# A change to a kernel

A Trainium2 kernel in Tile for eight cores. Each change is traced through the code before it is run; then its result is given, and at the end why.

## The inputs

From the reference program:

~~~python
kernel_name = 'mk_cond_resid_d2_seqx_r2_6e4bb0'
_drawn_inputs = setup_float32
def setup_float32(seed: int=0):
    np.random.seed(seed)
    _w = jnp.asarray
    def _rec_inputs():
        import jax
        import jax.numpy as jnp
        _rk = jax.random.key(0)
        x = -1.528e-05 + 0.9999 * jax.random.normal(jax.random.fold_in(_rk, 1), (128, 128, 512), jnp.float32)
        _lenS = 128 - jax.random.randint(jax.random.fold_in(_rk, 7), (128,), 0, max(1, 128 // 4) + 1, jnp.int32)
        _lenS2 = 128 - jax.random.randint(jax.random.fold_in(_rk, 8), (128,), 0, max(1, 128 // 4) + 1, jnp.int32)
        cond_1024 = -0.00608245 + 1.00131 * jax.random.normal(jax.random.fold_in(_rk, 11), (128, 512), jnp.float32)
        return (x, cond_1024)
    x, cond_1024 = _rec_inputs()
    def _L0_cond_setup():
        import jax, jax.numpy as jnp
        import numpy as np
        LATENT = 512
        key = jax.random.key(0)
        k1, k2, k3, k4 = jax.random.split(key, 4)
        B, T, D = (64, 256, LATENT)
        h_t = jax.random.normal(k1, (B, D), dtype=jnp.float32)
        z = jax.random.normal(k2, (B, T, D), dtype=jnp.float32)
        bound = 1.0 / np.sqrt(2 * D)
        W = jax.random.uniform(k3, (D, 2 * D), minval=-bound, maxval=bound, dtype=jnp.float32)
        b = jax.random.uniform(k4, (D,), minval=-bound, maxval=bound, dtype=jnp.float32)
        alpha = jnp.full((D,), 0.1, dtype=jnp.float32)
        return {'h_t': h_t, 'z': z, 'W': W, 'b': b, 'alpha': alpha}
    _L0_cond_all = _L0_cond_setup()
    _L0_cond_in = {k: v for k, v in _L0_cond_all.items() if k in ('W', 'b', 'alpha')}
    del _L0_cond_all
    def _L1_cond_setup():
        import jax, jax.numpy as jnp
        import numpy as np
        N, T, D, H = (64, 256, 512, 512)
        key = jax.random.key(0)
        k1, k2, k3, k4 = jax.random.split(key, 4)
        x = jax.random.normal(k1, (N, T, D), dtype=jnp.float32)
        h0 = jax.random.normal(k2, (N, H), dtype=jnp.float32)
        Wx = jax.random.normal(k3, (D, H), dtype=jnp.float32) / jnp.sqrt(jnp.float32(D))
        Wh = jax.random.normal(k4, (H, H), dtype=jnp.float32) / jnp.sqrt(jnp.float32(H))
        b = jnp.zeros((H,), dtype=jnp.float32)
        return {'x': x, 'h0': h0, 'Wx': Wx, 'Wh': Wh, 'b': b}
    _L1_cond_all = _L1_cond_setup()
    _L1_cond_in = {k: v for k, v in _L1_cond_all.items() if k in ('Wx', 'Wh', 'b')}
    del _L1_cond_all
    return {'x': x, 'cond_1024': cond_1024, 'L0_cond_W': _L0_cond_in['W'], 'L0_cond_b': _L0_cond_in['b'], 'L0_cond_alpha': _L0_cond_in['alpha'], 'L1_cond_Wx': _L1_cond_in['Wx'], 'L1_cond_Wh': _L1_cond_in['Wh'], 'L1_cond_b': _L1_cond_in['b']}
def setup_float32(seed=0):
    import zlib
    import numpy as np
    out = dict(_drawn_inputs(seed))
    spreads = {'L0_cond_alpha': (0.10000000149011612, 0.6), 'L1_cond_b': (0.0, 0.1)}
    factors = {'L0_cond_b': 26.719}
    for name, (base, spread) in spreads.items():
        noise = np.random.default_rng([zlib.crc32(name.encode()), seed]).standard_normal(out[name].shape)
        drawn = base * np.exp(spread * noise) if base else spread * noise
        out[name] = jnp.asarray(drawn.astype(out[name].dtype))
    for name, factor in factors.items():
        out[name] = (out[name] * factor).astype(out[name].dtype)
    return out
def setup_inputs():
    return {k: jnp.asarray(v).astype(jnp.bfloat16) for k, v in setup_float32(0).items()}
~~~

## The kernel

This version passes the check below.

~~~python
from concourse import bass, mybir
F32 = mybir.dt.float32
BF = mybir.dt.bfloat16
ACTF = mybir.ActivationFunctionType
ALU = mybir.AluOpType
ENG = mybir.EngineType
T = 128
NB = 16
D = 512
B = 16
LAG = 5
def input_shard_spec():
    return {
        "x": (("core_a", "core_b", "hbm"), None, None),
        "cond_1024": (("core_a", "core_b", "hbm"), None),
    }
def kernel(tc, ins, outs):
    nc = tc.nc
    out = outs[0]
    x = ins["x"]
    pe, act, dve, pool, sp = nc.tensor, nc.scalar, nc.vector, nc.gpsimd, nc.sync
    pid = nc.sync.partition_id()
    is0 = pid == 0
    from contextlib import ExitStack
    es = ExitStack()
    with es:
        cst = es.enter_context(tc.tile_pool(name="cst", bufs=1))
        recvp = es.enter_context(tc.tile_pool(name="recvp", bufs=1))
        ring = es.enter_context(tc.tile_pool(name="ring", bufs=1))
        psum = es.enter_context(tc.tile_pool(name="psum", bufs=1, space=bass.MemoryType.PSUM))
        ident = cst.tile([128, 128], BF, name="ident")
        wT = cst.tile([128, 8, 512], BF, name="wT")
        wx = cst.tile([128, 4, 512], BF, name="wx")
        wh = cst.tile([128, 4, 512], BF, name="wh")
        wnat = [cst.tile([128, 1024], BF, name=f"wnat{o}") for o in range(4)]
        zeros = cst.tile([128, 512], BF, name="zeros")
        condn = cst.tile([16, 512], BF, name="condn")
        small = cst.tile([12, 128], BF, name="small")
        cols = cst.tile([128, 12], F32, name="cols")
        leak = cst.tile([128, 4, 16], F32, name="leak")
        b1rep = cst.tile([128, 2, 4, 16], BF, name="b1rep")
        b0rep = cst.tile([128, 4, 8, 16], BF, name="b0rep")
        warm = cst.tile([128, 8], F32, name="warm")
        hinit = cst.tile([128, 4, 16], BF, name="hinit")
        GRP = ((0, 1), (1, 3), (3, 4))
        sg = [cst.tile([128, 16 * (b - a), 2], F32, name=f"sg{a}") for a, b in GRP]
        recv = [recvp.tile([128, 8, 512], BF, name=f"recv{j}") for j in range(NB)]
        def ptile(shape, dt, tag, bufs=1):
            return psum.tile(shape, dt, name=tag, tag=tag, bufs=bufs)
        def rtile(shape, dt, tag, bufs):
            return ring.tile(shape, dt, name=tag, tag=tag, bufs=bufs)
        u1 = ptile([128, 4, 8, 1, 16], F32, "u1")
        u2 = [ptile([128, 8, 2, 16], F32, f"u2{r}") for r in range(2)]
        u3 = ptile([128, 4, 8, 1, 16], F32, "u3")
        def u_blk(g, j):
            if g == 1:
                return u2[j % 2]
            return (u1, u2, u3)[g][:, j % 4]
        def u_m(m, j):
            g, mm = ((0, 0), (1, 0), (1, 1), (2, 0))[m]
            return u_blk(g, j)[:, :, mm, :]
        xs_t = {}
        def load_x(j, eng=None):
            t = rtile([128, 512], BF, "xs", 4)
            (eng or sp).dma_start(out=t[:], in_=x[:, 8 * j:8 * j + 8, :].rearrange("b t d -> t b d"))
            xs_t[j] = t
        w_t, xT_t, ZL_t, H0_t, X1_t, H1_t, YT_t, Y_t = ({} for _ in range(8))
        tt = ptile([128, 2, 4, 128], BF, "tt")
        def in_transpose(j, c):
            if c == 0:
                xT_t[j] = rtile([128, 4, 8, 16], BF, "xT", 4)
            pe.transpose(tt[:, 0, c, :], xs_t[j][:, 128 * c:128 * c + 128], ident[:])
        def in_evac(j, c, n=1):
            dve.tensor_copy(xT_t[j][:, c:c + n].rearrange("p c t b -> p c (t b)"), tt[:, 0, c:c + n, :])
        def zfill(j, c):
            if c == 0:
                ZL_t[j] = rtile([128, 8, 4, 16, 2], F32, "ZL", 3)
            pool.tensor_copy(ZL_t[j][:, :, c, :, 0], xT_t[j][:, c, :, :])
        def ubias(j, m, eng=None):
            (dve.tensor_copy if eng is None else eng.copy)(u_m(m, j), b0rep[:, m])
        def proj0(j, m, k):
            pe.matmul(u_m(m, j), wT[:, 4 + k, 128 * m:128 * m + 128], xT_t[j][:, k],
                      start=False, stop=False, skip_group_check=True)
        def wbias(q, h):
            if h == 0 and q not in w_t:
                w_t[q] = ptile([128, 4, 4, 16], F32, "w", 2)
            s = slice(2 * h, 2 * h + 2)
            dve.tensor_copy(w_t[q][:, s], b1rep[:])
        def proj1(q, m, k):
            j, h = divmod(q, 2)
            pe.matmul(w_t[q][:, :, m, :], wx[:, k, 128 * m:128 * m + 128],
                      X1_t[j][:, k, 4 * h:4 * h + 4, :],
                      start=False, stop=False, skip_group_check=True)
        def h0_prev(t, k):
            if t == 0:
                return hinit[:, k, :]
            j, i = divmod(t - 1, 8)
            return H0_t[j][:, k, i, :]
        def h1_prev(t, k):
            if t == 0:
                return hinit[:, k, :]
            j, i = divmod(t - 1, 8)
            return H1_t[j][:, k, i, :]
        def hl(t):
            j, i = divmod(t, 8)
            src = hinit[:] if t == 0 else H0_t[(t - 1) // 8][:, :, (t - 1) % 8, :]
            dve.tensor_tensor(ZL_t[j][:, i, :, :, 1], src, leak[:], ALU.mult)
        def mm0(t, k, m):
            j, i = divmod(t, 8)
            pe.matmul(u_m(m, j)[:, i, :], wT[:, k, 128 * m:128 * m + 128], h0_prev(t, k),
                      start=False, stop=False, skip_group_check=True)
        PH1 = [(0, 0), (0, 1), (0, 2), (0, 3)]
        PH2 = [(1, 0), (2, 0), (1, 1), (2, 1)]
        PH3 = [(3, 0), (3, 1), (1, 2), (2, 2), (3, 2), (1, 3), (2, 3), (3, 3)]
        v3 = None
        def l0_sig(t):
            j, i = divmod(t, 8)
            for g, (a, b) in enumerate(GRP):
                act.activation(sg[g][:, :, 1], u_blk(g, j)[:, i].rearrange("p c b -> p (c b)"), ACTF.Sigmoid)
        def l0_scan(t, vt):
            j, i = divmod(t, 8)
            for g, (a, b) in enumerate(GRP):
                dve.tensor_tensor_scan(vt[g][:].rearrange("p n w -> p (n w)"),
                                       sg[g][:].rearrange("p n w -> p (n w)"),
                                       ZL_t[j][:, i, a:b].rearrange("p c b w -> p (c b w)"),
                                       0.0, ALU.mult, ALU.add)
        def l0_tanh(t, vt):
            j, i = divmod(t, 8)
            if i == 0:
                H0_t[j] = rtile([128, 4, 8, 16], BF, "H0", 3)
            for g, (a, b) in enumerate(GRP):
                act.activation(H0_t[j][:, a:b, i, :], vt[g][:, :, 1].rearrange("p (c b) -> p c b", c=b - a), ACTF.Tanh)
        def x1add(a, b):
            j, i = divmod(a, 8)
            if i == 0:
                X1_t[j] = rtile([128, 4, 8, 16], BF, "X1", 4)
            s = slice(i, i + b - a)
            pool.tensor_tensor(X1_t[j][:, :, s, :], xT_t[j][:, :, s, :], H0_t[j][:, :, s, :], ALU.add)
        def mm1(t, m, k):
            q, i = divmod(t, 4)
            pe.matmul(w_t[q][:, i, m, :], wh[:, k, 128 * m:128 * m + 128], h1_prev(t, k),
                      start=False, stop=False, skip_group_check=True)
        def l1_act(t):
            q, i = divmod(t, 4)
            j, i8 = divmod(t, 8)
            if i8 == 0:
                H1_t[j] = rtile([128, 4, 8, 16], BF, "H1", 3)
            act.activation(H1_t[j][:, :, i8, :], w_t[q][:, i, :, :], ACTF.Tanh)
        def ysum(a, b):
            j, i = divmod(a, 8)
            if i == 0:
                YT_t[j] = rtile([128, 4, 8, 16], BF, "YT", 3)
            s = slice(i, i + b - a)
            pool.tensor_tensor(YT_t[j][:, :, s, :], X1_t[j][:, :, s, :], H1_t[j][:, :, s, :], ALU.add)
        def out_pe(j, c):
            if c == 0:
                Y_t[j] = rtile([128, 512], BF, "Y", 3)
            pe.transpose(tt[:, 1, c, :], YT_t[j][:, c].rearrange("p t b -> p (t b)"), ident[:])
        def out_evac(j, c):
            dve.tensor_copy(Y_t[j][:, 128 * c:128 * c + 128], tt[:, 1, c, :])
        cc = es.enter_context(tc.collective(replica_groups=[list(range(8))], shared_outs=[r[:] for r in recv], sems=NB))
        def send(j):
            inc = cc.remote_dma_broadcast_einops(recv[j][:], Y_t[j][:], remote_sem=cc.sems[j], repeat="R p f -> S p R f")
            cc.wait_inc(cc.sems[j], inc, acquire=[recv[j][:]])
        def store(j):
            for r in range(8):
                sp.dma_start(out=out[16 * r:16 * r + 16, 8 * j:8 * j + 8, :].rearrange("b t d -> t b d"),
                             in_=recv[j][:, r, :], cond=is0)
        def zero_bank(tile, n=1, w=512):
            for _ in range(n):
                pe.matmul(tile, zeros[:, 0:128], zeros[:, 0:w], start=True, stop=False, skip_group_check=True)
        W = ins["L0_cond_W"]
        with tc.manual_schedule(engines={ENG.PE, ENG.Activation, ENG.DVE, ENG.Pool}):
            sp.dma_start(out=wnat[0][:], in_=W[0:128, :])
            act.dma_start(out=wnat[1][:], in_=W[128:256, :])
            load_x(0)
            act.dma_start(out=wnat[2][:], in_=W[256:384, :])
            sp.dma_start(out=small[0:4, :], in_=ins["L0_cond_b"][:].rearrange("(c p) -> c p", c=4))
            act.dma_start(out=condn[:], in_=ins["cond_1024"][:, :])
            sp.dma_start(out=wnat[3][:], in_=W[384:512, :])
            dve.memset(zeros[:], 0.0)
            dve.memset(ident[:], 1.0)
            pool.affine_select(out=ident[:], in_=ident[:], pattern=[[-1, 128]], compare_op=ALU.is_equal,
                               fill=0.0, base=0, channel_multiplier=1)
            act.activation(warm[:], zeros[:, 0:8], ACTF.Sigmoid)
            sp.dma_start(out=small[4:8, :], in_=ins["L0_cond_alpha"][:].rearrange("(c p) -> c p", c=4))
            sp.dma_start(out=small[8:12, :], in_=ins["L1_cond_b"][:].rearrange("(c p) -> c p", c=4))
            load_x(1)
            sp.dma_start(out=wx[:], in_=ins["L1_cond_Wx"][:, :].rearrange("(k p) o -> p k o", p=128))
            load_x(2)
            sp.dma_start(out=wh[:], in_=ins["L1_cond_Wh"][:, :].rearrange("(k p) o -> p k o", p=128))
            for g in range(3):
                dve.memset(sg[g][:], 0.0)
            for u in (u1, u3):
                zero_bank(u[:].rearrange("p r t c b -> p (r t c b)"), 2)
            for u in u2:
                zero_bank(u[:].rearrange("p t c b -> p (t c b)"), 1, 256)
            ptag = ["w", "w", "v3"]
            def wtr(o, hf):
                n = 2 * o + 1 - hf
                tag = ptag[n % 3]
                pt = ptile([128, 2, 4, 128], BF, tag, 2 if tag == "w" else 1)
                for kk in range(4):
                    pe.transpose(pt[:, 0, kk, :], wnat[o][:, 128 * (4 * hf + kk):128 * (4 * hf + kk) + 128], ident[:])
                (dve.tensor_copy if hf else act.copy)(wT[:, 4 * hf:4 * hf + 4, 128 * o:128 * o + 128], pt[:, 0])
            def pr(m):
                for k in range(4):
                    proj0(0, m, k)
            wtr(0, 1)
            wtr(0, 0)
            wtr(1, 1)
            for c in range(4):
                in_transpose(0, c)
            in_evac(0, 0, 4)
            for c in range(4):
                zfill(0, c)
            wtr(1, 0)
            pc = tt[:].rearrange("p a c n -> p a (c n)")
            for c in range(4):
                pe.transpose(pc[:, 1, 16 * c:16 * c + 16], condn[:, 128 * c:128 * c + 128], ident[:16, :16])
            pe.transpose(pc[:, 1, 64:76], small[:], ident[:12, :12])
            dve.tensor_copy(hinit[:].rearrange("p c b -> p (c b)"), pc[:, 1, 0:64])
            dve.tensor_copy(cols[:], pc[:, 1, 64:76])
            dve.tensor_copy(b0rep[:].rearrange("p m t b -> p m (t b)"), cols[:, 0:4].unsqueeze(2).to_broadcast([128, 4, 128]))
            for m in range(4):
                ubias(0, m, act)
            dve.tensor_scalar(leak[:], cols[:, 4:8].unsqueeze(2).to_broadcast([128, 4, 16]), -1.0, 1.0, ALU.mult, ALU.add)
            wtr(2, 1)
            wtr(2, 0)
            pr(0)
            pr(1)
            hl(0)
            wtr(3, 1)
            wtr(3, 0)
            pr(2)
            pr(3)
            dve.tensor_copy(b1rep[:], cols[:, 8:12].unsqueeze(1).unsqueeze(3).to_broadcast([128, 2, 4, 16]))
            for q in (0, 1):
                w_t[q] = ptile([128, 4, 4, 16], F32, "w", 2)
                zero_bank(w_t[q][:].rearrange("p t m b -> p (t m b)"), 1, 256)
            dz_f32 = u1[:].rearrange("p r t c b -> p (r t c b)")[:, 384:512]
            for t in range(T + 24):
                j, i = divmod(t, 8)
                i4 = t % 4
                if i == 0 and j + 3 < NB:
                    load_x(j + 3)
                if i4 == 3 and t < T:
                    x1add(t - 3, t)
                late = [(0, 3)] if i == 7 else []
                ev = []
                if t < T:
                    for km in PH1:
                        if km not in late:
                            mm0(t, *km)
                c = i // 2
                if t < 2:
                    for cc_ in (2 * t, 2 * t + 1):
                        in_transpose(1, cc_)
                    ev.append(lambda t=t: in_evac(1, 2 * t, 2))
                elif j == 0 and i in (2, 3, 4, 5):
                    in_transpose(2, i - 2)
                    ev.append(lambda i=i: in_evac(2, i - 2))
                elif j > 0 and i % 2 == 0 and j + 2 < NB:
                    in_transpose(j + 2, c)
                    ev.append(lambda j=j, c=c: in_evac(j + 2, c))
                if i % 2 == 1 and j >= 2 and j - 2 < NB:
                    out_pe(j - 2, c)
                    ev.append(lambda j=j, c=c: out_evac(j - 2, c))
                if i4 in (2, 3):
                    q = t // 4
                    if q < T // 4:
                        ev.append(lambda q=q, h=i4 - 2: wbias(q, h))
                if t < T:
                    for km in PH2 + PH3 + late:
                        mm0(t, *km)
                    v3 = ptile([128, 16, 2], F32, "v3")
                    vt = [rtile([128, 16, 2], F32, "v1", 1), rtile([128, 32, 2], F32, "v2", 1), v3]
                    l0_sig(t)
                    if j + 1 < NB and i in (1, 2, 5):
                        ubias(j + 1, (1, 2, 5).index(i), act)
                    l0_scan(t, vt)
                    l0_tanh(t, vt)
                    if j + 1 < NB and i == 6:
                        ubias(j + 1, 3, act)
                    if ev:
                        ev.pop(0)()
                    if t + 1 < T:
                        hl(t + 1)
                for e in ev:
                    e()
                if t > 0 and i4 == 0 and t <= T:
                    x1add(t - 1, t)
                la, lb = [], []
                s = t - LAG
                if 0 <= s < T:
                    la = [lambda m=m, k=k: mm1(s, m, k) for m in range(4) for k in range(4)]
                if i4 in (0, 1):
                    q = t // 4 - 1
                    if 0 <= q < T // 4:
                        lb = [lambda m=m, k=k: proj1(q, m, k) for m in (2 * i4, 2 * i4 + 1) for k in range(4)]
                elif j + 1 < NB:
                    m = (2, 3, 6, 7).index(i)
                    lb = [lambda k=k: proj0(j + 1, m, k) for k in range(4)]
                if t < 17:
                    need = 1216 - 256 - 16 * len(la) - (64 if i4 in (0, 1) else 128) * len(lb)
                    need -= 256 if t < 2 else 128 if (t < 6 or t % 2 == 0) else 0
                    while need > 0:
                        n = min(need, 128)
                        lb.append(lambda n=n: pe.matmul(dz_f32[:, 0:n], zeros[:, 0:128], zeros[:, 0:n], start=False, stop=False,
                                                        skip_group_check=True))
                        need -= n
                head = 6 if i4 == 0 else 0
                for f in la[:head]:
                    f()
                la = la[head:]
                na, nb = len(la), len(lb)
                ia = 0
                for ib in range(nb):
                    upto = (ib * na) // nb
                    for f in la[ia:upto]:
                        f()
                    ia = max(ia, upto)
                    lb[ib]()
                for f in la[ia:]:
                    f()
                if 0 <= s < T:
                    l1_act(s)
                if j + 1 < NB and i4 in (0, 2):
                    zfill(j + 1, i // 2)
                q = t // 4 - 2
                if 0 <= q < T // 4 and i4 in (1, 3):
                    a = 4 * q + (0 if i4 == 1 else 2)
                    ysum(a, a + 2)
                if i == 7 and j >= 2 and j - 2 < NB:
                    send(j - 2)
                    store(j - 2)
~~~

## The check

Each version is built for the chip and then run in the instruction-level simulator with its race detector on. The run must end, and the outputs must be finite and agree with the reference within bounds. A version can fail by a data race, a semaphore race, a deadlock, NaN or inf, wrong values, a read of memory that it has not written, or a refusal by the build. The simulator fills memory that was never written with NaN and refuses most reads of bytes that still belong to an earlier tile. Tile gives a tile its slot at its first write; tiles of one tag take their slots in the order in which the code first writes them, while other ready work may be reordered; a deadlock over slots is found when the kernel is built.

## Change 1, to the kernel above

~~~diff
--- before.py
+++ after.py
@@ -64,7 +64,7 @@
             t = rtile([128, 512], BF, "xs", 4)
             (eng or sp).dma_start(out=t[:], in_=x[:, 8 * j:8 * j + 8, :].rearrange("b t d -> t b d"))
             xs_t[j] = t
-        w_t, xT_t, ZL_t, H0_t, X1_t, H1_t, YT_t, Y_t = ({} for _ in range(8))
+        wf_t, w_t, xT_t, ZL_t, H0_t, X1_t, H1_t, YT_t, Y_t = ({} for _ in range(9))
         tt = ptile([128, 2, 4, 128], BF, "tt")
         def in_transpose(j, c):
             if c == 0:
@@ -83,7 +83,8 @@
                       start=False, stop=False, skip_group_check=True)
         def wbias(q, h):
             if h == 0 and q not in w_t:
-                w_t[q] = ptile([128, 4, 4, 16], F32, "w", 2)
+                wf_t[q] = ptile([128, 2, 4, 4, 16], F32, "w", 2)
+                w_t[q] = wf_t[q][:, 0]
             s = slice(2 * h, 2 * h + 2)
             dve.tensor_copy(w_t[q][:, s], b1rep[:])
         def proj1(q, m, k):
@@ -236,9 +237,9 @@
             pr(3)
             dve.tensor_copy(b1rep[:], cols[:, 8:12].unsqueeze(1).unsqueeze(3).to_broadcast([128, 2, 4, 16]))
             for q in (0, 1):
-                w_t[q] = ptile([128, 4, 4, 16], F32, "w", 2)
-                zero_bank(w_t[q][:].rearrange("p t m b -> p (t m b)"), 1, 256)
-            dz_f32 = u1[:].rearrange("p r t c b -> p (r t c b)")[:, 384:512]
+                wf_t[q] = ptile([128, 2, 4, 4, 16], F32, "w", 2)
+                w_t[q] = wf_t[q][:, 0]
+                zero_bank(wf_t[q][:].rearrange("p a t m b -> p (a t m b)"))
             for t in range(T + 24):
                 j, i = divmod(t, 8)
                 i4 = t % 4
@@ -304,12 +305,13 @@
                 if t < 17:
                     need = 1216 - 256 - 16 * len(la) - (64 if i4 in (0, 1) else 128) * len(lb)
                     need -= 256 if t < 2 else 128 if (t < 6 or t % 2 == 0) else 0
+                    dz = wf_t[1 if t < LAG else (t - LAG) // 4][:, 1].rearrange("p t m b -> p (t m b)")
                     while need > 0:
                         n = min(need, 128)
-                        lb.append(lambda n=n: pe.matmul(dz_f32[:, 0:n], zeros[:, 0:128], zeros[:, 0:n], start=False, stop=False,
+                        lb.append(lambda n=n, dz=dz: pe.matmul(dz[:, 0:n], zeros[:, 0:128], zeros[:, 0:n], start=False, stop=False,
                                                         skip_group_check=True))
                         need -= n
-                head = 6 if i4 == 0 else 0
+                head = 6 if i4 == 0 else 9 if i == 2 else 13 if i == 7 else 0
                 for f in la[:head]:
                     f()
                 la = la[head:]
~~~

### Trace

1. The diff, in order.
   - The dict line adds `wf_t`, so nine names are bound from `range(9)`.
   - `wbias` allocates `wf_t[q]` as [128, 2, 4, 4, 16] F32 under tag "w" (2 slots); `w_t[q]` becomes its half 0.
   - The loop for q = 0, 1 allocates the same shape, and `zero_bank` now covers 512 columns. `dz_f32`, a view of `u1` columns 384:512, is removed.
   - In the filler block, `dz` is half 1 of `wf_t[1 if t < LAG else (t - LAG) // 4]`, bound into the lambda.
   - `head` gains 9 at i == 2 and 13 at i == 7.

2. PSUM space. The old "w" tile had 4·4·16 = 256 fp32, or 1024 bytes, padded to a bank. The new one has 512 fp32, or 2048 bytes, exactly one bank. `wtr` already puts [128, 2, 4, 128] BF = 2048 bytes under the same tag. The banks are u1, u20, u21, u3, tt, w×2 and v3, eight in all, as before. No growth.

3. Shapes and operands. `wf_t[q][:, 0]` is [128, 4, 4, 16], and `w_t[q][:, s]`, `[:, :, m, :]` and `[:, i, m, :]` index it as before. Slicing a slice also occurs in `u_blk` followed by `[:, :, mm, :]`, with the same rank arithmetic. `zero_bank` receives a [128, 512] output and `zeros[:, 0:512]`; `zeros` is [128, 512], and the Trainium skill's PSUM page permits 512 fp32 columns per matmul, one bank. `dz` is [128, 256], with n at most 128. All legal.

4. Name lookup: does `wf_t[...]` always exist? For t = 0..4 the index is 1; for t = 5..8 it is 0; for 9..12 it is 1; for 13..16 it is 2. Tiles 0 and 1 exist before the loop. Tile 2 is created by `wbias(2, 0)`, queued in `ev` at t = 10 (i4 = 2, q = 2) and run in that trip. No KeyError at t = 13.

5. Could a filler touch a tile whose slot has already been handed on? Tile 2 takes tile 0's slot at its first write, t = 10. Tile 0's last uses are `mm1(3)`, its fillers and `l1_act(3)`, at t = 8. Tile 3 is first written at t = 14 and takes tile 1's slot; tile 1's last uses are at t = 12. Releases precede reuse in code order, so no slot cycle appears.

6. Same-bank traffic between engines: PE fills half 1 while ACT reads half 0 in `l1_act(s)`. At t = 9, s = 4 and the fillers go to tile 1, which `l1_act(4)` reads. Likewise `wbias(1, 0)` on DVE at t = 6 writes tile 1 while the t = 6 fillers go to tile 0. Both halves belong to one tile in one bank, and Tile orders any same-bank pair of engines within a tensor. A filler at t = 10 therefore waits for `l1_act(4)`, issued in trip 9, which waits only on earlier PE work. This costs time but forms no cycle.

7. The `head` expression. At i == 2, nine `mm1` calls go first; at i == 7, thirteen. `la` holds 16 entries or none, and slicing an empty list is harmless. The remainder is spread over `lb`, and the tail loop runs `la[ia:]`. Each `mm1(s)` with s at least 1 needs `l1_act(s - 1)`, issued one trip before, and `w_t[q]` filled by `wbias`. For s = 5 at t = 10, q = 1, and both its bias halves were written at t = 6 and 7. Only the order of sums changes, which is no correctness matter.

8. Written bits in half 0 for q ≥ 2. The Trainium skill's PSUM page says DVE writes neither set nor clear the bits, and a matmul without the first flag adds where the bit is set. `zero_bank` sets all 512 columns with start=True on both slots after the last `wtr` transpose there. Nothing later uses start=True on those banks, so bias plus products still accumulate.

9. Half 1: who writes it before each filler? For tiles 0 and 1, the 512-column `zero_bank` does, under the same tile name. Covered for t = 0..12.

10. Tile 2 at t = 13: does a filler run, and who has written its half 1? Here i4 = 1, s = 8, `la` = 16, `lb` = 8 (`proj1`, q = 2). need = 1216 − 256 − 256 − 512 = 192, with nothing subtracted because t is odd and at least 6. Two fillers run, n = 128 then n = 64.
    The only writes to tile 2 before that are `wbias(2, 0)` and `wbias(2, 1)` at t = 10 and 11, covering `w_t[2][:, 0:2]` and `[:, 2:4]`, all in half 0, plus the `proj1` matmuls, also half 0. No line writes half 1 of tile 2.

11. Is the filler a pure write there? It is issued with `start=False`, and by step 8 the columns' bits are set from the earlier `zero_bank`. The PSUM rule makes that an add onto the stored element, hence a read-modify-write. Those bytes were last written under tile 0: zeros from `zero_bank` and zero-valued fillers at t = 5..8. Numerically 0 + 0 = 0, and no instruction reads half 1 afterwards, so outputs would be unharmed on silicon. The check, however, refuses most reads of bytes that still belong to an earlier tile. The add at t = 13 is the first access to half 1 of tile 2, and it consumes tile 0's bytes.

12. Could `wbias` have claimed the whole tile? It stores [128, 2, 4, 16] slices, 128 columns each, so two calls cover columns 0..255. Columns 256..511 remain tile 0's. The old filler target, `u1`, was never reallocated and was zeroed entirely; moving the target to a rotating tile is what opens the gap.

13. Weighing. Space, shapes, lookups, slot order, bank sharing and the `head` change all close. What remains is the t = 13 filler into the unwritten half of tile 2, certain on every schedule because no write exists at all. The doubt is whether the accumulate side of a matmul counts as a read in that check; if it does not, the zeros are harmless and the version passes. The forecast is a refused read of another tile's bytes.

Verdict before the run: it reads memory that it has not written, or goes out of bounds (chance of passing: 35 in 100).

### Result

The version read memory that it had not written, or went out of bounds.

~~~text
concourse.bass_interp.WorkerFailure: Worker process crashed during simulation: 1 (exit code 1), 2 (exit code 1), 3 (exit code 1), 4 (exit code 1), 5 (exit code 1), 6 (exit code 1), 7 (exit code 1), 8 (exit code 1)
Worker 1 raised RuntimeError: Attempt to read data for psum tensor w_809 (id: 27) accessed memory that's potentially conflicting with
- w_273 (line 49, id: 14)
(The other workers' errors are in this exception's `raised`, and on stderr.)
~~~

## Trying a fix

Steps 10 to 12 found it: the t = 13 filler adds into half 1 of tile 2, likely `w_809`, whose bytes still belong to tile 0, likely `w_273`. Fillers at t = 13 to 16 need that half written first; `wbias(2, 0)` can do so. No later tile takes fillers.

~~~diff
--- before.py
+++ after.py
@@ -86,4 +86,6 @@
                 wf_t[q] = ptile([128, 2, 4, 4, 16], F32, "w", 2)
                 w_t[q] = wf_t[q][:, 0]
+            if q == 2 and h == 0:
+                dve.memset(wf_t[q][:, 1], 0.0)
             s = slice(2 * h, 2 * h + 2)
             dve.tensor_copy(w_t[q][:, s], b1rep[:])
~~~

The memset writes all 256 fp32 columns of half 1 at t = 10, and both bias copies complete half 0 by t = 11, before the first matmul on tile 2 at t = 12. Tile 0's last uses are at t = 8, so the slot wait closes no cycle. The zeros are safe whether the bits are set or clear, and no PSUM is added. A remaining risk is a second fault hidden behind the refusal; none is visible in the other filler targets. Chance of passing: 91 in 100.

The patched version passed the check.

The pass bears out steps 10 to 12: half 1 of `wf_t[2]` lacked a write of its own. It does not show that a chip (not run) needed one. The patch supplies that write and gives up no part of the change. It puts zeros over zeros in columns that no output uses, so it only quiets the check: the kernel computes what it computed before. The cost is one DVE memset at t = 10, ahead of the bias copy. Should fillers run past t = 16, `q == 2` would have to cover later tiles as well.

## Why change 1 failed

The rule that decides is the check's: most reads of bytes that still belong to an earlier tile are refused, and an accumulating matmul reads them. That a matmul without the first flag adds where the written bit is set comes from the Trainium skill's PSUM page. Before the change the fillers hit `u1`, one tile zeroed in full and never reallocated. On a chip (not run) the harm would be nil by the code: half 1 holds zeros, the fillers add zeros, and no output uses it.

The trace in hindsight. The forecast was right. Steps 10 to 12 decided it; the count of 192, hence two fillers at t = 13, holds. The result settles the doubt of step 13: the accumulate does count as a read. Four side claims are false. Step 6, "Likewise": at t = 6 `wbias(1, 0)` writes tile 1 and the fillers write tile 0, which are two tiles in two banks, so that pair is no same-bank traffic. Step 10, "The only writes to tile 2 before that": twelve of the `mm1(8)` matmuls of trip 13 also come before the first filler and write tile 2, though only its half 0, so the conclusion stands. Step 11, "no instruction reads half 1 afterwards": the second filler at t = 13 and the fillers at t = 14, 15 and 16 (need 64, 192 and 64) accumulate there too, still with zeros. Step 7, "Only the order of sums changes": at i == 2 and i == 7 `lb` holds `proj0` into the u banks and zero fillers into half 1, and `mm1` keeps its own order, so no element's sum is reordered.

To carry over. When accumulating matmuls without the start flag are moved into a tile that rotates through a tag's slots, check that every column they touch whose written bit is still set was first written under that very allocation, even if the bytes hold zeros from the previous one. Where the bit is clear the matmul overwrites instead of adding.
